# A change to a kernel

A Trainium2 kernel in Tile. Each change is traced through the code before it is run; then its result is given, and at the end why.

## The inputs

From the reference program:

~~~python
kernel_name = 'mk_adj_ffn_d2_adj_256_032f1b'
~~~

The reference program's inputs, by name, type and shape:

~~~text
x: float32 [128, 64, 256]
adj: int32 [128, 64, 64]
L0_gnn_W: float32 [256, 256]
L0_gnn_a: float32 [512, 1]
L0_ffn_router_w: float32 [8, 256]
L0_ffn_w1: float32 [8, 256, 256]
L0_ffn_b1: float32 [8, 256]
L0_ffn_w2: float32 [8, 256, 256]
L0_ffn_b2: float32 [8, 256]
L1_gnn_W: float32 [256, 256]
L1_gnn_a: float32 [512, 1]
L1_ffn_Wg: float32 [256, 8]
L1_ffn_bg: float32 [8]
L1_ffn_bias: float32 [8]
L1_ffn_W1: float32 [8, 256, 512]
L1_ffn_b1: float32 [8, 512]
L1_ffn_W2: float32 [8, 512, 256]
L1_ffn_b2: float32 [8, 256]
~~~

## The kernel

This version passes the check below.

~~~python
from contextlib import ExitStack
import concourse.bass as bass
import concourse.tile as tile
from concourse import mybir
from concourse.masks import make_identity, make_upper_triangular
from concourse._compat import with_exitstack
F32 = mybir.dt.float32
I32 = mybir.dt.int32
AF = mybir.ActivationFunctionType
ALU = mybir.AluOpType
AX = mybir.AxisListType
SP = mybir.EngineType.SP
ORDERED = {SP, mybir.EngineType.PE, mybir.EngineType.DVE, mybir.EngineType.Activation}
P = 128
NG = 64
D = 256
KD = D // P
E = 8
TT = 4
TB = TT * P
NEG_BIG = 9000000000000000.0
LN_EPS = 1e-5
ALPHA = 0.2
SL = 256
ST = SL // P
ROW = [D + 2, D + 4]
META = D
@with_exitstack
def adj_ffn_kernel(
    ctx: ExitStack,
    tc: tile.TileContext,
    x: bass.AP,
    adj: bass.AP,
    gnn_w: list,
    gnn_a: list,
    router: list,
    w1: list,
    b1: list,
    w2: list,
    b2: list,
    bg: bass.AP,
    gbias: bass.AP,
    out: bass.AP,
):
    nc = tc.nc
    N = x.shape[0]
    NT = N // P
    NB = N // TB
    CUT = NB // 2 + 2
    CAP = N + 2 * SL
    SB = 2 * TB // SL
    LAG = 2
    SF = SB * LAG + E - 1
    KS = (2 * LAG + 2) * SB // 2
    HC = [w.shape[2] // P for w in w1]
    O2 = [KD * h * P for h in HC]
    OB2 = [o + h * D for o, h in zip(O2, HC)]
    OB1 = [o + D for o in OB2]
    WC = [o + h for o, h in zip(OB1, HC)]
    const = ctx.enter_context(tc.tile_pool(name="const", bufs=1))
    work = ctx.enter_context(tc.tile_pool(name="work", bufs=3))
    small = ctx.enter_context(tc.tile_pool(name="small", bufs=2))
    slot = ctx.enter_context(tc.tile_pool(name="slot", bufs=2))
    ps_c = ctx.enter_context(tc.tile_pool(name="ps_c", bufs=2, space=bass.MemoryType.PSUM))
    ps_s = ctx.enter_context(tc.tile_pool(name="ps_s", bufs=1, space=bass.MemoryType.PSUM))
    x_t = x.rearrange("(b t p) d -> b p t d", t=TT, p=P)
    adj_t = adj.rearrange("(b t p) j -> b p t j", t=TT, p=P)
    out_t = out.rearrange("(b t p) d -> b p t d", t=TT, p=P)
    def dram(name, shape):
        return nc.dram_tensor(name, shape, F32, kind="Internal").ap()
    lists = [dram(f"lists{l}", (E * CAP + E * SL, ROW[l])) for l in range(2)]
    bcat = [dram(f"bcat{l}", (E, P, D + HC[l])) for l in range(2)]
    mid = dram("mid", (N, D))
    res = [dram(f"res{i}", (2 * N, D)) for i in range(2)]
    mid_t = mid.rearrange("(b t p) d -> b p t d", t=TT, p=P)
    res_t = [r.rearrange("(b t p k) d -> b p t (k d)", t=TT, p=P, k=2) for r in res]
    sums_t = [mid_t, out_t]
    def part(b):
        return int(b >= CUT)
    ident = const.tile([P, P], F32, name="ident")
    make_identity(nc, ident)
    imod = const.tile([P, NG], F32, name="imod")
    nc.gpsimd.tensor_tensor(imod, ident[:, 0:NG], ident[:, NG : 2 * NG], ALU.add)
    same = const.tile([P, P], F32, name="same")
    nc.gpsimd.memset(same, 0.0)
    for g in range(2):
        r = slice(g * NG, (g + 1) * NG)
        nc.gpsimd.memset(same[r, r], 1.0)
    before = const.tile([P, P], F32, name="before")
    make_upper_triangular(nc, before, 1.0, diag=False)
    ones = const.tile([P, P], F32, name="ones")
    nc.gpsimd.memset(ones, 1.0)
    nhalf = const.tile([P, TT], F32, name="nhalf")
    nc.gpsimd.memset(nhalf, -0.5)
    order = const.tile([P, E], F32, name="order")
    eidx = const.tile([P, E + 1], F32, name="eidx")
    start = const.tile([P, E], F32, name="start")
    upto = const.tile([P, E, E], F32, name="upto")
    nc.gpsimd.memset(upto, 0.0)
    for e in range(E):
        nc.gpsimd.memset(order[:, e : e + 1], float(E - e))
        nc.gpsimd.memset(eidx[:, e : e + 1], float(e))
        nc.gpsimd.memset(start[:, e : e + 1], float(e * CAP))
        nc.gpsimd.memset(upto[:, e, 0 : e + 1], 1.0)
    nc.gpsimd.memset(eidx[:, E : E + 1], float(E))
    def counted(name, shape, pattern, base, mult):
        ti = work.tile(shape, I32, tag="adj", name=f"{name}_i")
        nc.gpsimd.iota(ti, pattern=pattern, base=base, channel_multiplier=mult)
        t = const.tile(shape, F32, name=name)
        nc.vector.tensor_copy(t, ti)
        return t
    token2 = counted("token2", [P, NT], [[2 * P, NT]], 0, 2)
    token = counted("token", [P, NT], [[P, NT]], 0, 1)
    place = counted("place", [P, ST], [[P, ST]], 0, 1)
    places = counted("places", [P, SL], [[1, SL]], 0, 0)
    steps = counted("steps", [P, KS], [[SL, KS]], 0, 0)
    snum = counted("snum", [P, SF], [[1, SF]], 0, 0)
    pad = const.tile([P, ST, ROW[1]], F32, name="pad")
    nc.gpsimd.memset(pad, 0.0)
    nc.gpsimd.memset(pad[:, :, META : META + 1], float(2 * N))
    nc.gpsimd.memset(pad[:, :, META + 1 : META + 2], -1.0)
    pT_bd = [const.tile([P, TT, P], F32, name=f"pT_bd{i}") for i in range(3)]
    for t in pT_bd:
        nc.gpsimd.memset(t, 0.0)
    gw = []
    for l in range(2):
        gw.append(const.tile([P, KD, D + 2], F32, name=f"gw{l}"))
        av = const.tile([P, KD, 2], F32, name=f"av{l}")
        nc.sync.dma_start(
            out=gw[l][:, :, 0:D], in_=gnn_w[l].rearrange("(k p) f -> p k f", p=P)
        )
        nc.sync.dma_start(out=av, in_=gnn_a[l])
        wt = work.tile([P, KD, D], F32, tag="xt", name=f"wt{l}", bufs=2)
        for o in range(KD):
            pt = ps_c.tile([P, D], F32, tag="a", name=f"pwt{l}_{o}")
            for k in range(KD):
                nc.tensor.transpose(
                    pt[:, k * P : (k + 1) * P], gw[l][:, k, o * P : (o + 1) * P], ident
                )
            nc.vector.tensor_copy(wt[:, o, :], pt)
        for k in range(KD):
            pa = ps_c.tile([P, 2], F32, tag="a", name=f"pa{l}_{k}")
            for o in range(KD):
                nc.tensor.matmul(
                    pa,
                    lhsT=wt[:, o, k * P : (k + 1) * P],
                    rhs=av[:, o, :],
                    start=(o == 0),
                    stop=(o == KD - 1),
                )
            nc.vector.tensor_copy(gw[l][:, k, D : D + 2], pa)
    rw = []
    for l in range(2):
        t = const.tile([P, KD, E], F32, name=f"rw{l}")
        nc.sync.dma_start(out=t, in_=router[l].rearrange("(k p) e -> p k e", p=P))
        rw.append(t)
    gb2 = const.tile([P, 2, E], F32, name="gb2")
    nc.sync.dma_start(out=gb2[:, 0, :], in_=bg.partition_broadcast(P))
    nc.sync.dma_start(out=gb2[:, 1, :], in_=gbias.partition_broadcast(P))
    def gather_biases(l):
        tb = work.tile([P, E, D + HC[l]], F32, tag="yb", name=f"tb{l}", bufs=2)
        nc.sync.dma_start(
            out=tb[:, :, 0:D],
            in_=b2[l].rearrange("e d -> (e d)").partition_broadcast(P).rearrange(
                "p (e d) -> p e d", e=E
            ),
        )
        nc.sync.dma_start(out=tb[:, :, D : D + HC[l]], in_=b1[l])
        if l == 0:
            nc.vector.tensor_scalar(tb[:, :, 0:D], tb[:, :, 0:D], -2.0, None, ALU.add)
        return tb
    def put_biases(l, tb):
        nc.sync.dma_start(out=bcat[l].rearrange("e p d -> p e d"), in_=tb)
    def ln_stats(xb, name):
        st = small.tile([P, TT, 6], F32, tag="st", name=f"st_{name}")
        mv = small.tile([P, TT, 2], F32, tag="mv", name=f"mv_{name}", bufs=4)
        for t in range(TT):
            nc.vector.bn_stats(st[:, t, :], xb[:, t, :])
            nc.vector.bn_aggr(mv[:, t, :], st[:, t, :])
        ve = small.tile([P, TT], F32, tag="ve", name=f"ve_{name}")
        nc.vector.tensor_scalar(ve, mv[:, :, 1], LN_EPS, None, ALU.add)
        rs = small.tile([P, TT], F32, tag="rs", name=f"rs_{name}", bufs=4)
        nc.gpsimd.tensor_tensor(rs, ve, nhalf, ALU.pow)
        return mv, rs
    def ln_apply(xb, stats, outs, name):
        mv, rs = stats
        nb = small.tile([P, TT], F32, tag="nb", name=f"nb_{name}", bufs=4)
        nc.vector.scalar_tensor_tensor(nb, mv[:, :, 0], -1.0, rs, ALU.mult, ALU.mult)
        for t in range(TT):
            nc.scalar.activation(
                outs(t), xb[:, t, :], AF.Identity, bias=nb[:, t : t + 1], scale=rs[:, t : t + 1]
            )
        return nb
    def transposed(src, tag, ptag, name):
        xt = work.tile([P, KD, TB], F32, tag=tag, name=f"xt_{name}", bufs=2)
        for k in range(KD):
            pt = ps_c.tile([P, TB], F32, tag=ptag, name=f"pt_{name}_{k}")
            for t in range(TT):
                nc.tensor.transpose(
                    pt[:, t * P : (t + 1) * P], src[:, t, k * P : (k + 1) * P], ident
                )
            if k % 2 == 0:
                nc.vector.tensor_copy(xt[:, k, :], pt)
            else:
                nc.scalar.copy(xt[:, k, :], pt)
        return xt
    def attend(l, b, blk):
        name = f"g{l}_{b}"
        xs, yb, ai = blk["in"]
        if l > 0:
            for t in range(TT):
                for k in range(2):
                    nc.vector.scalar_tensor_tensor(
                        xs[:, t, :],
                        yb[:, t, k * D : (k + 1) * D],
                        cs[:, b * TT + t, k : k + 1],
                        xs[:, t, :],
                        ALU.mult,
                        ALU.add,
                    )
        yield
        stats = ln_stats(xs, name)
        m = work.tile([P, TT, NG], F32, tag="cap", name=f"cap_{name}")
        nc.gpsimd.tensor_scalar(m, ai, 0.0, -NEG_BIG, ALU.is_le, ALU.mult)
        yield
        xn = work.tile([P, TT, D], F32, tag="xn", name=f"xn_{name}", bufs=2)
        ln_apply(xs, stats, lambda t: xn[:, t, :], name)
        yield
        xt = transposed(xn, "xt", "a", name)
        yield
        wh = work.tile([P, TT, D + 2], F32, tag="wh", name=f"wh_{name}")
        for t in range(TT):
            pw = ps_c.tile([P, D + 2], F32, tag="a", name=f"pw_{name}_{t}")
            for k in range(KD):
                nc.tensor.matmul(
                    pw,
                    lhsT=xt[:, k, t * P : (t + 1) * P],
                    rhs=gw[l][:, k, :],
                    start=(k == 0),
                    stop=(k == KD - 1),
                )
            nc.scalar.copy(wh[:, t, :], pw)
        yield
        sm2 = work.tile([P, TT, NG], F32, tag="sm2", name=f"sm2_{name}")
        nc.vector.tensor_tensor(
            sm2,
            imod.unsqueeze(1).to_broadcast([P, TT, NG]),
            wh[:, :, D + 1 : D + 2].to_broadcast([P, TT, NG]),
            ALU.mult,
        )
        yield
        pe = ps_c.tile([P, TT, NG], F32, tag="a", name=f"pe_{name}")
        nc.tensor.matmul(pe, lhsT=same, rhs=sm2, start=True, stop=False)
        nc.tensor.matmul(
            pe,
            lhsT=ident,
            rhs=wh[:, :, D : D + 1].to_broadcast([P, TT, NG]),
            start=False,
            stop=True,
        )
        ee = work.tile([P, TT, NG], F32, tag="ee", name=f"ee_{name}")
        if l == 1:
            nc.scalar.copy(ee, pe)
            nc.vector.scalar_tensor_tensor(ee, ee, ALPHA, ee, ALU.mult, ALU.max)
            nc.vector.tensor_tensor(ee, ee, m, ALU.add)
        else:
            nc.vector.tensor_tensor(ee, pe, m, ALU.add)
        mx = small.tile([P, TT], F32, tag="emx", name=f"emx_{name}")
        nc.vector.tensor_reduce(mx, ee, AX.X, ALU.max, negate=True)
        sm = small.tile([P, TT], F32, tag="esm", name=f"esm_{name}")
        for t in range(TT):
            nc.scalar.activation(
                ee[:, t, :], ee[:, t, :], AF.Exp, bias=mx[:, t : t + 1],
                accum_out=sm[:, t : t + 1],
            )
        yield
        rc = small.tile([P, TT], F32, tag="erc", name=f"erc_{name}")
        nc.vector.reciprocal(rc, sm)
        nc.vector.tensor_tensor(ee, ee, rc.unsqueeze(2).to_broadcast([P, TT, NG]), ALU.mult)
        yield
        pp = ps_c.tile([NG, TT, P], F32, tag="a", name=f"pp_{name}")
        for t in range(TT):
            nc.tensor.transpose(pp[:, t, :], ee[:, t, :], ident)
        pT = pT_bd[(NB * l + b + l) % 3]
        nc.vector.tensor_copy(pT[0:NG, :, 0:NG], pp[:, :, 0:NG])
        nc.scalar.copy(pT[NG:P, :, NG:P], pp[:, :, NG:P])
        yield
        po, ex = [], []
        for h in range(TT // 2):
            po.append(ps_c.tile([P, 2, D], F32, tag="a", name=f"po_{name}_{h}"))
            for j in range(2):
                nc.tensor.matmul(
                    po[h][:, j, :],
                    lhsT=pT[:, 2 * h + j, :],
                    rhs=wh[:, 2 * h + j, 0:D],
                    start=True,
                    stop=True,
                )
            ex.append(work.tile([P, 2, D], F32, tag="ex", name=f"ex_{name}_{h}"))
            nc.scalar.activation(ex[h], po[h], AF.Exp)
        yield
        xb = work.tile([P, TT, D], F32, tag="xb", name=f"xb_{name}")
        blk["xb"] = xb
        rs = [slice(2 * h, 2 * h + 2) for h in range(TT // 2)]
        for h, r in enumerate(rs):
            nc.vector.scalar_tensor_tensor(xb[:, r, :], po[h], 0.0, xs[:, r, :], ALU.max, ALU.add)
        yield
        for h, r in enumerate(rs):
            nc.vector.scalar_tensor_tensor(
                xb[:, r, :], ex[h], 1.0, xb[:, r, :], ALU.min, ALU.add
            )
    def largest(lg, name):
        mx = small.tile([P, TT], F32, tag="mx", name=f"mx_{name}", bufs=4)
        nc.vector.tensor_reduce(mx, lg, AX.X, ALU.max)
        eq = small.tile([P, TT, E], F32, tag="eq", name=f"eq_{name}")
        nc.vector.tensor_tensor(
            eq, lg, mx.unsqueeze(2).to_broadcast([P, TT, E]), ALU.is_equal
        )
        nc.vector.tensor_tensor(
            eq, eq, order.unsqueeze(1).to_broadcast([P, TT, E]), ALU.mult
        )
        mo = small.tile([P, TT], F32, tag="mo", name=f"mo_{name}", bufs=4)
        nc.vector.tensor_reduce(mo, eq, AX.X, ALU.max)
        oh = small.tile([P, TT, E], F32, tag="oh", name=f"oh_{name}", bufs=4)
        nc.vector.tensor_tensor(
            oh, eq, mo.unsqueeze(2).to_broadcast([P, TT, E]), ALU.is_equal
        )
        return mx, mo, oh
    cs = const.tile([P, NT, 2], F32, name="cs")
    base = [start, start]
    done = [None, None]
    written = [[], []]
    filled = [[], []]
    summed = []
    def unordered(group, ins, keep=()):
        tc.declare_no_dep(
            ins.ins, group=group, keep=[i.ins for i in keep], reason="different rows"
        )
        tc.add_to_no_dep_group(group, ins.ins)
    def route(l, b, blk):
        name = f"r{l}_{b}"
        xb = blk["xb"]
        stats = ln_stats(xb, name)
        yield
        tn = work.tile([P, TT, ROW[1]], F32, tag="tn", name=f"tn_{name}")
        nb = ln_apply(xb, stats, lambda t: tn[:, t, 0:D], name)
        if l == 0:
            rs1 = small.tile([P, TT], F32, tag="rs1", name=f"rs1_{name}")
            nc.vector.tensor_scalar(rs1, stats[1], 1.0, None, ALU.add)
        yield
        tT = transposed(tn, "tT", "r", name)
        yield
        pl = ps_c.tile([P, TT, E], F32, tag="r", name=f"pl_{name}")
        for t in range(TT):
            for k in range(KD):
                nc.tensor.matmul(
                    pl[:, t, :],
                    lhsT=tT[:, k, t * P : (t + 1) * P],
                    rhs=rw[l][:, k, :],
                    start=(k == 0),
                    stop=(k == KD - 1),
                )
        lg = small.tile([P, TT, E], F32, tag="lg", name=f"lg_{name}")
        if l == 0:
            nc.vector.tensor_copy(lg, pl)
        else:
            nc.vector.tensor_tensor(lg, pl, gb2[:, 0:1, :].to_broadcast([P, TT, E]), ALU.add)
            nc.vector.tensor_tensor(lg, lg, gb2[:, 1:2, :].to_broadcast([P, TT, E]), ALU.add)
        m1, o1, oh1 = largest(lg, f"{name}a")
        if l == 0:
            for t in range(TT):
                nc.scalar.activation(
                    xb[:, t, :], xb[:, t, :], AF.Identity, bias=nb[:, t : t + 1],
                    scale=rs1[:, t : t + 1],
                )
        ins = nc.gpsimd.dma_start(out=sums_t[l][b], in_=xb)
        if l == 1:
            unordered("sums", ins)
            summed.append(ins)
        yield
        l2 = small.tile([P, TT, E], F32, tag="l2", name=f"l2_{name}")
        nc.vector.scalar_tensor_tensor(l2, oh1, -1e30, lg, ALU.mult, ALU.add)
        m2, o2, oh2 = largest(l2, f"{name}b")
        mm = small.tile([P, TT, E], F32, tag="mm", name=f"mm_{name}")
        nc.vector.tensor_tensor(mm, oh1, oh2, ALU.add)
        q = small.tile([P, TT], F32, tag="q", name=f"q_{name}")
        nc.vector.tensor_tensor(q, m2, m1, ALU.subtract)
        yield
        nc.scalar.activation(q, q, AF.Exp)
        yield
        r = slice(b * TT, (b + 1) * TT)
        c1 = small.tile([P, TT], F32, tag="c1", name=f"c1_{name}")
        nc.vector.tensor_scalar(c1, q, 1.0, None, ALU.add)
        nc.vector.tensor_scalar(
            tn[:, :, META + 1 : META + 2], o1.unsqueeze(2), -1.0, float(E), ALU.mult, ALU.add
        )
        if l == 0:
            nc.vector.tensor_copy(tn[:, :, META : META + 1], token2[:, r].unsqueeze(2))
            w1st, w2nd, less = cs[:, r, 0:1], cs[:, r, 1:2], 0.0
        else:
            nc.vector.tensor_copy(tn[:, :, META : META + 1], token[:, r].unsqueeze(2))
            w1st, w2nd, less = tn[:, :, META + 2 : META + 3], tn[:, :, META + 3 : META + 4], 1.0
        nc.vector.reciprocal(w1st, c1.unsqueeze(2))
        nc.vector.scalar_tensor_tensor(
            w2nd, q.unsqueeze(2), less, w1st, ALU.subtract, ALU.mult
        )
        yield
        pn = ps_c.tile([P, 2, TT * E], F32, tag="r", name=f"pn_{name}")
        mf = mm.rearrange("p t e -> p (t e)")
        nc.tensor.matmul(pn[:, 0, :], lhsT=before, rhs=mf, start=True, stop=True)
        nc.tensor.matmul(pn[:, 1, :], lhsT=ones, rhs=mf, start=True, stop=True)
        at = small.tile([P, TT + 1, E], F32, tag="at", name=f"at_{name}", bufs=3)
        nc.vector.tensor_copy(at[:, 0, :], base[l])
        for t in range(TT):
            nc.vector.tensor_tensor(
                at[:, t + 1, :], at[:, t, :], pn[:, 1, t * E : (t + 1) * E], ALU.add
            )
        base[l] = at[:, TT, :]
        ps = small.tile([P, TT, E], F32, tag="ps", name=f"ps_{name}")
        nc.vector.tensor_tensor(
            ps, pn[:, 0, :].rearrange("p (t e) -> p t e", e=E), at[:, 0:TT, :], ALU.add
        )
        pos = small.tile([P, 2, TT], F32, tag="pos", name=f"pos_{name}")
        for k, oh in enumerate((oh1, oh2)):
            nc.vector.tensor_tensor(oh, oh, ps, ALU.mult)
            nc.vector.tensor_reduce(pos[:, k, :], oh, AX.X, ALU.add)
        ix = small.tile([P, 2, TT], I32, tag="ix", name=f"ix_{name}")
        nc.vector.tensor_copy(ix, pos)
        yield
        wr = []
        for t in range(TT):
            for k in range(2):
                ins = nc.gpsimd.indirect_dma_start(
                    out=lists[l],
                    out_offset=bass.IndirectOffsetOnAxis(ap=ix[:, k, t : t + 1], axis=0),
                    in_=tn[:, t, 0 : ROW[l]],
                    in_offset=None,
                )
                unordered(f"lists{l}", ins, keep=filled[l])
                wr.append(ins)
        written[l].append(wr)
        yield
        if b - (CUT if b >= CUT and l == 0 else 0) >= LAG:
            slots.take(l, b, SB, plan(l, f"p{l}_{b}", SB, False))
        if b == NB - 1 or (l == 0 and b == CUT - 1):
            fill_up(l, b)
            slots.take(l, b, SF, plan(l, f"p{l}_{b}r", SF, True), True)
    def fill_up(l, b):
        bi = small.tile([P, E], I32, tag="bi", name=f"bi{l}_{b}")
        nc.vector.tensor_copy(bi, base[l])
        wr = []
        for e in range(E):
            r = nc.values_load(
                bi[0:1, e : e + 1], engines=[SP], min_val=0, max_val=E * CAP - SL,
                skip_runtime_bounds_check_because="a list ends within its room",
            )
            ins = nc.sync.dma_start(
                out=lists[l][bass.ds(r, SL), :].rearrange("(t p) d -> p t d", p=P),
                in_=pad[:, :, 0 : ROW[l]],
            )
            unordered(f"lists{l}", ins)
            wr.append(ins)
        written[l].append(wr)
        filled[l].extend(wr)
    def plan(l, name, n, last):
        if done[l] is None:
            du = small.tile([P, E + 1], F32, tag="du", name=f"du_{name}", bufs=3)
            nc.vector.tensor_scalar(du, eidx, float(CAP // SL), None, ALU.mult)
            done[l] = du
        lf = small.tile([P, E], F32, tag="lf", name=f"lf_{name}")
        nc.vector.scalar_tensor_tensor(lf, done[l][:, 0:E], -float(SL), base[l], ALU.mult, ALU.add)
        gt = small.tile([P, E, KS], F32, tag="gt", name=f"gt_{name}")
        if not last:
            nc.vector.tensor_scalar(lf, lf, float(SL - 1), None, ALU.subtract)
        nc.vector.tensor_tensor(
            gt,
            lf.unsqueeze(2).to_broadcast([P, E, KS]),
            steps.unsqueeze(1).to_broadcast([P, E, KS]),
            ALU.is_gt,
        )
        ns = small.tile([P, E], F32, tag="ns", name=f"ns_{name}")
        nc.vector.tensor_reduce(ns, gt, AX.X, ALU.add)
        cu = small.tile([P, E, E], F32, tag="cu", name=f"cu_{name}")
        nc.vector.tensor_tensor(cu, upto, ns.unsqueeze(1).to_broadcast([P, E, E]), ALU.mult)
        cum = small.tile([P, E], F32, tag="cum", name=f"cum_{name}")
        nc.vector.tensor_reduce(cum, cu, AX.X, ALU.add)
        ge = small.tile([P, SF, E + 1], F32, tag="ge", name=f"ge_{name}")
        nc.vector.tensor_tensor(
            ge[:, 0:n, 0:E],
            cum.unsqueeze(1).to_broadcast([P, n, E]),
            snum[:, 0:n].unsqueeze(2).to_broadcast([P, n, E]),
            ALU.is_le,
        )
        es = small.tile([P, SF], F32, tag="es", name=f"es_{name}", bufs=5)
        nc.vector.tensor_reduce(es[:, 0:n], ge[:, 0:n, 0:E], AX.X, ALU.add)
        pv = small.tile([P, E + 1], F32, tag="pv", name=f"pv_{name}")
        nc.vector.tensor_tensor(pv[:, 0:E], cum, ns, ALU.subtract)
        nc.vector.tensor_scalar(pv[:, E : E + 1], eidx[:, 0:1], float(SB * LAG), None, ALU.add)
        w = small.tile([P, E + 1], F32, tag="w", name=f"w_{name}")
        nc.vector.tensor_tensor(w, done[l], pv, ALU.subtract)
        nc.vector.tensor_tensor(
            ge[:, 0:n, :],
            eidx.unsqueeze(1).to_broadcast([P, n, E + 1]),
            es[:, 0:n].unsqueeze(2).to_broadcast([P, n, E + 1]),
            ALU.is_equal,
        )
        nc.vector.tensor_tensor(
            ge[:, 0:n, :], ge[:, 0:n, :], w.unsqueeze(1).to_broadcast([P, n, E + 1]), ALU.mult
        )
        us = small.tile([P, SF], F32, tag="us", name=f"us_{name}")
        nc.vector.tensor_reduce(us[:, 0:n], ge[:, 0:n, :], AX.X, ALU.add)
        tab = small.tile([P, 2, SF], I32, tag="tab", name=f"tab_{name}", bufs=5)
        nc.vector.tensor_tensor(tab[:, 0, 0:n], us[:, 0:n], snum[:, 0:n], ALU.add)
        nc.vector.tensor_scalar(tab[:, 1, 0:n], es[:, 0:n], float(E - 1), None, ALU.min)
        if last:
            tk = ns
        else:
            tk = small.tile([P, E], F32, tag="tk", name=f"tk_{name}")
            nc.vector.tensor_scalar(tk, pv[:, 0:E], -1.0, float(n), ALU.mult, ALU.add)
            nc.vector.scalar_tensor_tensor(tk, tk, 0.0, ns, ALU.max, ALU.min)
        du = small.tile([P, E + 1], F32, tag="du", name=f"du2_{name}", bufs=3)
        nc.vector.tensor_copy(du[:, E : E + 1], done[l][:, E : E + 1])
        nc.vector.tensor_tensor(du[:, 0:E], done[l][:, 0:E], tk, ALU.add)
        done[l] = du
        if last:
            at = small.tile([P, E], F32, tag="bu", name=f"bu_{name}")
            nc.vector.tensor_scalar(at, du[:, 0:E], float(SL), None, ALU.mult)
            base[l] = at
        return es, tab, sum(written[l], [])
    def fetch(l, name, s, tab, filled):
        u = nc.values_load(
            tab[0:1, 0, s : s + 1], engines=[SP], min_val=0, max_val=(E * CAP + E * SL) // SL - 1,
            skip_runtime_bounds_check_because="the plan's units are within the lists",
        )
        xg = slot.tile([P, ST, ROW[1]], F32, tag="xg", name=f"xg_{name}", bufs=8)
        ins = nc.sync.dma_start(
            out=xg[:, :, 0 : ROW[l]],
            in_=lists[l][bass.ds(u * SL, SL), :].rearrange("(t p) d -> p t d", p=P),
        )
        unordered(f"lists{l}", ins, keep=filled)
        return xg
    class Slots:
        def __init__(self):
            self.all = []
            self.nf = self.nw = self.nx = self.nh = self.ny = 0
            self.limit = 0
            self.ready = None
            self.last = []
        def take(self, l, b, n, plan, rest=False):
            es, tab, ins = plan
            for s in range(n):
                self.all.append(
                    {"l": l, "s": s, "es": es, "tab": tab, "filled": ins,
                     "part": part(b), "sums": list(summed), "rest": rest}
                )
        def fetch(self):
            self.limit = self.nf
            while self.nf < min(len(self.all), self.ny + 8):
                sl = self.all[self.nf]
                sl["xg"] = fetch(sl["l"], f"s{self.nf}", sl["s"], sl["tab"], sl["filled"])
                self.nf += 1
        def weights(self):
            k = self.nw
            self.nw += 1
            sl = self.all[k]
            l = sl["l"]
            e = nc.values_load(
                sl["tab"][0:1, 1, sl["s"] : sl["s"] + 1], engines=[SP], min_val=0, max_val=E - 1,
                skip_runtime_bounds_check_because="the plan's experts are below E",
            )
            wc = slot.tile([P, WC[l]], F32, tag="wc", name=f"wc_s{k}", bufs=4)
            nc.sync.dma_start(
                out=wc[:, 0 : O2[l]].rearrange("p (k f) -> p k f", k=KD),
                in_=w1[l][bass.ds(e, 1), :, :].rearrange("o (k p) f -> p (o k) f", p=P),
            )
            nc.sync.dma_start(
                out=wc[:, O2[l] : OB2[l]].rearrange("p (k f) -> p k f", k=HC[l]),
                in_=w2[l][bass.ds(e, 1), :, :].rearrange("o (k p) f -> p (o k) f", p=P),
            )
            nc.sync.dma_start(
                out=wc[:, OB2[l] : WC[l]],
                in_=bcat[l][bass.ds(e, 1), :, :].rearrange("o p f -> (o p) f"),
            )
            sl["wc"] = wc
        def ahead(self):
            while self.nw < min(self.ny + 4, len(self.all)):
                self.weights()
        def x(self):
            k = self.nx
            if k == min(self.limit, self.nf) or k > self.nh:
                return
            self.nx += 1
            sl = self.all[k]
            self.ahead()
            xg = sl["xg"]
            px = ps_s.tile([P, KD, SL], F32, tag="px", name=f"px_s{k}")
            for c in range(KD):
                for t in range(ST):
                    nc.tensor.transpose(
                        px[:, c, t * P : (t + 1) * P], xg[:, t, c * P : (c + 1) * P], ident
                    )
            xT = slot.tile([P, KD, SL], F32, tag="xT", name=f"xT_s{k}")
            nc.vector.tensor_copy(xT, px)
            to = slot.tile([P, ST], I32, tag="to", name=f"to_s{k}", bufs=8)
            other = xg[:, :, META + 1], sl["es"][:, sl["s"] : sl["s"] + 1]
            if sl["l"] == 0:
                nc.vector.scalar_tensor_tensor(
                    to, *other, xg[:, :, META], ALU.not_equal, ALU.add
                )
            else:
                if sl["rest"]:
                    free = slot.tile([P, ST], F32, tag="free", name=f"free_s{k}")
                    nc.vector.tensor_tensor(free, xg[:, :, META], place, ALU.subtract)
                    le = slot.tile([P, ST, SL], F32, tag="le", name=f"le_s{k}", bufs=1)
                    for t in range(ST):
                        nc.vector.tensor_scalar(
                            le[:, t, :], places, free[:, t : t + 1], None, ALU.is_ge
                        )
                    sl["le"] = le
                else:
                    nc.vector.tensor_copy(to, xg[:, :, META])
                cf = slot.tile([P, ST], F32, tag="cf", name=f"cf_s{k}", bufs=6)
                nc.vector.scalar_tensor_tensor(
                    cf, *other, xg[:, :, META + 3], ALU.not_equal, ALU.mult
                )
                nc.vector.tensor_tensor(cf, cf, xg[:, :, META + 2], ALU.add)
                sl["cf"] = cf
            sl["xT"], sl["to"] = xT, to
        def spare(self, k):
            sl = self.all[k]
            at = sl["xg"][:, :, META]
            le = sl["le"]
            pu = ps_c.tile([P, ST], F32, tag="r", name=f"pu_s{k}")
            for u in range(ST):
                for t in range(ST):
                    nc.tensor.matmul(
                        pu[:, u : u + 1],
                        lhsT=le[:, t, u * P : (u + 1) * P],
                        rhs=ones[:, 0:1],
                        start=(t == 0),
                        stop=(t == ST - 1),
                    )
            ix = slot.tile([P, ST], F32, tag="ix", name=f"ix_s{k}")
            nc.vector.scalar_tensor_tensor(ix, place, -2.0 * N, pu, ALU.add, ALU.add)
            nc.vector.scalar_tensor_tensor(ix, at, 2.0 * N, ix, ALU.is_equal, ALU.mult)
            nc.vector.tensor_tensor(sl["to"], ix, at, ALU.add)
        def h(self):
            k = self.nh
            self.weighted()
            if k == self.nx or k == self.ny + 2:
                return
            self.nh += 1
            sl = self.all[k]
            l = sl["l"]
            wc, xT = sl["wc"], sl["xT"]
            hT = slot.tile([P, HC[l], SL], F32, tag="hT", name=f"hT_s{k}")
            for f in range(0, HC[l], 2):
                ph = ps_s.tile([P, 2, SL], F32, tag="ph", name=f"ph_s{k}_{f}", bufs=2)
                for j in range(2):
                    for c in range(KD):
                        o = c * HC[l] * P + (f + j) * P
                        nc.tensor.matmul(
                            ph[:, j, :],
                            lhsT=wc[:, o : o + P],
                            rhs=xT[:, c, :],
                            start=(c == 0),
                            stop=(c == KD - 1),
                        )
                for j in range(2):
                    nc.scalar.activation(
                        hT[:, f + j, :], ph[:, j, :], AF.Gelu if l == 0 else AF.Relu,
                        bias=wc[:, OB1[l] + f + j : OB1[l] + f + j + 1],
                    )
            sl["hT"] = hT
            if l == 1 and sl["rest"]:
                self.spare(k)
        def y(self):
            k = self.ny
            self.weighted()
            if k == self.nh:
                return
            self.ny += 1
            sl = self.all[k]
            l = sl["l"]
            wc, hT = sl["wc"], sl["hT"]
            py = ps_s.tile([P, ST, D], F32, tag="py", name=f"py_s{k}")
            for t in range(ST):
                for f in range(HC[l]):
                    nc.tensor.matmul(
                        py[:, t, :],
                        lhsT=hT[:, f, t * P : (t + 1) * P],
                        rhs=wc[:, O2[l] + f * D : O2[l] + (f + 1) * D],
                        start=(f == 0),
                        stop=(f == HC[l] - 1),
                    )
            ys = slot.tile([P, ST, D], F32, tag="ys", name=f"ys_s{k}", bufs=4)
            nc.vector.tensor_tensor(
                ys, py, wc[:, OB2[l] : OB1[l]].unsqueeze(1).to_broadcast([P, ST, D]), ALU.add
            )
            sl["ys"] = ys
            for t in range(ST):
                if l == 0:
                    ins = nc.gpsimd.indirect_dma_start(
                        out=res[sl["part"]],
                        out_offset=self.row(sl, t),
                        in_=ys[:, t, :],
                        in_offset=None,
                        bounds_check=2 * N - 1,
                        oob_is_err=False,
                    )
                    unordered(f"res{sl['part']}", ins)
            if l == 1:
                self.ready = k
            self.ahead()
        def row(self, sl, t):
            return bass.IndirectOffsetOnAxis(ap=sl["to"][:, t : t + 1], axis=0)
        def weighted(self):
            k = self.ready
            if k is None:
                return
            self.ready = None
            sl = self.all[k]
            ys, cf = sl["ys"], sl["cf"]
            now = []
            for t in range(ST):
                nc.scalar.activation(
                    ys[:, t, :], ys[:, t, :], AF.Identity, scale=cf[:, t : t + 1]
                )
                ins = nc.gpsimd.indirect_dma_start(
                    out=out,
                    out_offset=self.row(sl, t),
                    in_=ys[:, t, :],
                    in_offset=None,
                    compute_op=ALU.add,
                )
                unordered("sums", ins, keep=self.last + sl["sums"])
                now.append(ins)
            self.last = now
    def load_block(l, b):
        xs = work.tile([P, TT, D], F32, tag="xs", name=f"xs{l}_{b}")
        yb = None
        nc.sync.dma_start(out=xs, in_=(mid_t if l else x_t)[b])
        if l:
            yb = work.tile([P, TT, 2 * D], F32, tag="yb", name=f"yb{l}_{b}", bufs=2)
            nc.sync.dma_start(out=yb, in_=res_t[part(b)][b])
        ai = work.tile([P, TT, NG], I32, tag="adj", name=f"adj{l}_{b}")
        nc.sync.dma_start(out=ai, in_=adj_t[b])
        return xs, yb, ai
    def rest_of_lists(l):
        for e in range(E):
            r = E * CAP + e * SL
            nc.sync.dma_start(
                out=lists[l][r : r + SL, :].rearrange("(t p) d -> p t d", p=P),
                in_=pad[:, :, 0 : ROW[l]],
            )
    tb0 = gather_biases(0)
    ctx.enter_context(tc.manual_schedule(engines=ORDERED))
    slots = Slots()
    blks = [{"l": 0, "b": b} for b in range(NB)] + [{}] + [{"l": 1, "b": b} for b in range(NB)]
    def there(i):
        return 0 <= i < len(blks) and blks[i]
    def load(i):
        if there(i):
            k = blks[i]
            if k["l"]:
                assert all(s["l"] or s["part"] != part(k["b"]) for s in slots.all[slots.ny :])
            k["in"] = load_block(k["l"], k["b"])
            k["a"] = attend(k["l"], k["b"], k)
    def a(i, n=1):
        if there(i):
            for _ in range(n):
                next(blks[i]["a"], None)
    def r(i, n=1):
        if there(i):
            k = blks[i]
            if "r" not in k:
                k["r"] = route(k["l"], k["b"], k)
            for _ in range(n):
                next(k["r"], None)
    h, y, x = slots.h, slots.y, slots.x
    load(0)
    load(1)
    put_biases(0, tb0)
    load(2)
    a(0, 3)
    a(1, 2)
    for t in range(-1, len(blks)):
        n = t + 1
        more = slots.nf - slots.ny > SB or len(slots.all) - slots.ny > SB
        if t >= 0 and t + 3 != NB + 1:
            load(t + 3)
        if t == 1:
            put_biases(1, gather_biases(1))
            rest_of_lists(0)
        if t == 2:
            rest_of_lists(1)
        a(n)
        h()
        x()
        a(n)
        r(t - 1)
        a(n)
        h()
        r(t)
        slots.fetch()
        if more:
            x()
        a(n)
        r(t)
        if t >= 0:
            a(t + 2)
        y()
        a(n)
        (h if more else x)()
        r(t)
        a(n)
        y()
        if t >= 0:
            a(t + 2)
        if more:
            x()
        a(n)
        r(t)
        h()
        a(n)
        if more:
            y()
        x()
        a(n)
        h()
        r(n)
        y()
        a(t + 2)
        r(t)
        r(t)
        y()
        slots.fetch()
        x()
        r(n)
        r(t)
        if t + 3 == NB + 1:
            load(t + 3)
    r(len(blks) - 1)
    slots.fetch()
    h()
    x()
    while slots.ny < len(slots.all):
        h()
        x()
        y()
        slots.fetch()
    slots.weighted()
def kernel(**inputs):
    import numpy as _np
    import concourse.bacc as _bacc
    from concourse.bass_utils import run_bass_kernel_spmd as _run
    a = {n: _np.ascontiguousarray(v) for n, v in inputs.items()}
    def laid(v):
        return _np.ascontiguousarray(v)
    def scores(v):
        return laid(v.reshape(2, KD, P).transpose(2, 1, 0))
    def hidden(v):
        return laid(v.reshape(E, -1, P).transpose(2, 0, 1))
    nc = _bacc.Bacc("TRN2", target_bir_lowering=False, num_devices=1)
    arrays = {}
    def given(name, v):
        arrays[f"in_{name}_dram"] = v
        return nc.dram_tensor(
            f"in_{name}_dram", v.shape, mybir.dt.from_np(v.dtype), kind="ExternalInput"
        ).ap()
    n, g, d = a["x"].shape
    args = [
        given("x", a["x"].reshape(n * g, d)),
        given("adj", a["adj"].reshape(n * g, g)),
        [given(f"gnn_w{l}", a[f"L{l}_gnn_W"]) for l in range(2)],
        [given(f"gnn_a{l}", scores(a[f"L{l}_gnn_a"])) for l in range(2)],
        [given("router0", laid(a["L0_ffn_router_w"].T)), given("router1", a["L1_ffn_Wg"])],
        [given("w1_0", a["L0_ffn_w1"]), given("w1_1", a["L1_ffn_W1"])],
        [given("b1_0", hidden(a["L0_ffn_b1"])), given("b1_1", hidden(a["L1_ffn_b1"]))],
        [given("w2_0", a["L0_ffn_w2"]), given("w2_1", a["L1_ffn_W2"])],
        [given("b2_0", a["L0_ffn_b2"]), given("b2_1", a["L1_ffn_b2"])],
        given("bg", a["L1_ffn_bg"]),
        given("bias", a["L1_ffn_bias"]),
    ]
    out = nc.dram_tensor("out_dram", (n * g, d), F32, kind="ExternalOutput").ap()
    with tile.TileContext(nc) as tc:
        adj_ffn_kernel(tc, *args, out)
    r = _run(nc, [arrays], core_ids=[0])
    return r.results[0]["out_dram"].reshape(n, g, d)
~~~

## The check

Each version is built for the chip and then run in the instruction-level simulator with its race detector on. The run must end, and the outputs must be finite and agree with the reference within bounds. A version can fail by a data race, a semaphore race, a deadlock, NaN or inf, wrong values, a read of memory that it has not written, or a refusal by the build. The simulator fills memory that was never written with NaN and refuses most reads of bytes that still belong to an earlier tile. Tile gives a tile its slot at its first write; tiles of one tag take their slots in the order in which the code first writes them, while other ready work may be reordered; a deadlock over slots is found when the kernel is built.

## Change 1, to the kernel above

~~~diff
--- before.py
+++ after.py
@@ -49,6 +49,7 @@
     CUT = NB // 2 + 2
     CAP = N + 2 * SL
     SB = 2 * TB // SL
+    FIRST = 3
     LAG = 2
     SF = SB * LAG + E - 1
     KS = (2 * LAG + 2) * SB // 2
@@ -77,6 +78,7 @@
     sums_t = [mid_t, out_t]
     def part(b):
         return int(b >= CUT)
+    ctx.enter_context(tc.manual_schedule(engines=ORDERED))
     ident = const.tile([P, P], F32, name="ident")
     make_identity(nc, ident)
     imod = const.tile([P, NG], F32, name="imod")
@@ -86,12 +88,12 @@
     for g in range(2):
         r = slice(g * NG, (g + 1) * NG)
         nc.gpsimd.memset(same[r, r], 1.0)
+    nhalf = const.tile([P, TT], F32, name="nhalf")
+    nc.gpsimd.memset(nhalf, -0.5)
     before = const.tile([P, P], F32, name="before")
     make_upper_triangular(nc, before, 1.0, diag=False)
     ones = const.tile([P, P], F32, name="ones")
     nc.gpsimd.memset(ones, 1.0)
-    nhalf = const.tile([P, TT], F32, name="nhalf")
-    nc.gpsimd.memset(nhalf, -0.5)
     order = const.tile([P, E], F32, name="order")
     eidx = const.tile([P, E + 1], F32, name="eidx")
     start = const.tile([P, E], F32, name="start")
@@ -103,18 +105,6 @@
         nc.gpsimd.memset(start[:, e : e + 1], float(e * CAP))
         nc.gpsimd.memset(upto[:, e, 0 : e + 1], 1.0)
     nc.gpsimd.memset(eidx[:, E : E + 1], float(E))
-    def counted(name, shape, pattern, base, mult):
-        ti = work.tile(shape, I32, tag="adj", name=f"{name}_i")
-        nc.gpsimd.iota(ti, pattern=pattern, base=base, channel_multiplier=mult)
-        t = const.tile(shape, F32, name=name)
-        nc.vector.tensor_copy(t, ti)
-        return t
-    token2 = counted("token2", [P, NT], [[2 * P, NT]], 0, 2)
-    token = counted("token", [P, NT], [[P, NT]], 0, 1)
-    place = counted("place", [P, ST], [[P, ST]], 0, 1)
-    places = counted("places", [P, SL], [[1, SL]], 0, 0)
-    steps = counted("steps", [P, KS], [[SL, KS]], 0, 0)
-    snum = counted("snum", [P, SF], [[1, SF]], 0, 0)
     pad = const.tile([P, ST, ROW[1]], F32, name="pad")
     nc.gpsimd.memset(pad, 0.0)
     nc.gpsimd.memset(pad[:, :, META : META + 1], float(2 * N))
@@ -122,14 +112,15 @@
     pT_bd = [const.tile([P, TT, P], F32, name=f"pT_bd{i}") for i in range(3)]
     for t in pT_bd:
         nc.gpsimd.memset(t, 0.0)
-    gw = []
-    for l in range(2):
+    gw, av = [], []
+    def load_gw(l):
         gw.append(const.tile([P, KD, D + 2], F32, name=f"gw{l}"))
-        av = const.tile([P, KD, 2], F32, name=f"av{l}")
+        av.append(const.tile([P, KD, 2], F32, name=f"av{l}"))
         nc.sync.dma_start(
             out=gw[l][:, :, 0:D], in_=gnn_w[l].rearrange("(k p) f -> p k f", p=P)
         )
-        nc.sync.dma_start(out=av, in_=gnn_a[l])
+        nc.sync.dma_start(out=av[l], in_=gnn_a[l])
+    def make_gw(l):
         wt = work.tile([P, KD, D], F32, tag="xt", name=f"wt{l}", bufs=2)
         for o in range(KD):
             pt = ps_c.tile([P, D], F32, tag="a", name=f"pwt{l}_{o}")
@@ -137,26 +128,31 @@
                 nc.tensor.transpose(
                     pt[:, k * P : (k + 1) * P], gw[l][:, k, o * P : (o + 1) * P], ident
                 )
-            nc.vector.tensor_copy(wt[:, o, :], pt)
+            nc.scalar.copy(wt[:, o, :], pt)
         for k in range(KD):
             pa = ps_c.tile([P, 2], F32, tag="a", name=f"pa{l}_{k}")
             for o in range(KD):
                 nc.tensor.matmul(
                     pa,
                     lhsT=wt[:, o, k * P : (k + 1) * P],
-                    rhs=av[:, o, :],
+                    rhs=av[l][:, o, :],
                     start=(o == 0),
                     stop=(o == KD - 1),
                 )
-            nc.vector.tensor_copy(gw[l][:, k, D : D + 2], pa)
-    rw = []
-    for l in range(2):
-        t = const.tile([P, KD, E], F32, name=f"rw{l}")
-        nc.sync.dma_start(out=t, in_=router[l].rearrange("(k p) e -> p k e", p=P))
-        rw.append(t)
+            nc.scalar.copy(gw[l][:, k, D : D + 2], pa)
+    rw = [const.tile([P, KD, E], F32, name=f"rw{l}") for l in range(2)]
     gb2 = const.tile([P, 2, E], F32, name="gb2")
-    nc.sync.dma_start(out=gb2[:, 0, :], in_=bg.partition_broadcast(P))
-    nc.sync.dma_start(out=gb2[:, 1, :], in_=gbias.partition_broadcast(P))
+    def load_router():
+        for l in range(2):
+            nc.sync.dma_start(out=rw[l], in_=router[l].rearrange("(k p) e -> p k e", p=P))
+        nc.sync.dma_start(out=gb2[:, 0, :], in_=bg.partition_broadcast(P))
+        nc.sync.dma_start(out=gb2[:, 1, :], in_=gbias.partition_broadcast(P))
+    def counted(name, shape, pattern, base, mult):
+        ti = work.tile(shape, I32, tag="cap", name=f"{name}_i")
+        nc.gpsimd.iota(ti, pattern=pattern, base=base, channel_multiplier=mult)
+        t = const.tile(shape, F32, name=name)
+        nc.vector.tensor_copy(t, ti)
+        return t
     def gather_biases(l):
         tb = work.tile([P, E, D + HC[l]], F32, tag="yb", name=f"tb{l}", bufs=2)
         nc.sync.dma_start(
@@ -191,7 +187,7 @@
                 outs(t), xb[:, t, :], AF.Identity, bias=nb[:, t : t + 1], scale=rs[:, t : t + 1]
             )
         return nb
-    def transposed(src, tag, ptag, name):
+    def transposed(src, tag, ptag, name, both):
         xt = work.tile([P, KD, TB], F32, tag=tag, name=f"xt_{name}", bufs=2)
         for k in range(KD):
             pt = ps_c.tile([P, TB], F32, tag=ptag, name=f"pt_{name}_{k}")
@@ -199,7 +195,7 @@
                 nc.tensor.transpose(
                     pt[:, t * P : (t + 1) * P], src[:, t, k * P : (k + 1) * P], ident
                 )
-            if k % 2 == 0:
+            if k % 2 == 0 and not both:
                 nc.vector.tensor_copy(xt[:, k, :], pt)
             else:
                 nc.scalar.copy(xt[:, k, :], pt)
@@ -226,7 +222,7 @@
         xn = work.tile([P, TT, D], F32, tag="xn", name=f"xn_{name}", bufs=2)
         ln_apply(xs, stats, lambda t: xn[:, t, :], name)
         yield
-        xt = transposed(xn, "xt", "a", name)
+        xt = transposed(xn, "xt", "a", name, l == 0 and b < FIRST)
         yield
         wh = work.tile([P, TT, D + 2], F32, tag="wh", name=f"wh_{name}")
         for t in range(TT):
@@ -348,7 +344,7 @@
             rs1 = small.tile([P, TT], F32, tag="rs1", name=f"rs1_{name}")
             nc.vector.tensor_scalar(rs1, stats[1], 1.0, None, ALU.add)
         yield
-        tT = transposed(tn, "tT", "r", name)
+        tT = transposed(tn, "tT", "r", name, l == 0 and b < FIRST)
         yield
         pl = ps_c.tile([P, TT, E], F32, tag="r", name=f"pl_{name}")
         for t in range(TT):
@@ -736,10 +732,12 @@
                 unordered("sums", ins, keep=self.last + sl["sums"])
                 now.append(ins)
             self.last = now
-    def load_block(l, b):
+    def load_block(l, b, first=None):
         xs = work.tile([P, TT, D], F32, tag="xs", name=f"xs{l}_{b}")
         yb = None
         nc.sync.dma_start(out=xs, in_=(mid_t if l else x_t)[b])
+        if first:
+            first()
         if l:
             yb = work.tile([P, TT, 2 * D], F32, tag="yb", name=f"yb{l}_{b}", bufs=2)
             nc.sync.dma_start(out=yb, in_=res_t[part(b)][b])
@@ -753,18 +751,16 @@
                 out=lists[l][r : r + SL, :].rearrange("(t p) d -> p t d", p=P),
                 in_=pad[:, :, 0 : ROW[l]],
             )
-    tb0 = gather_biases(0)
-    ctx.enter_context(tc.manual_schedule(engines=ORDERED))
     slots = Slots()
     blks = [{"l": 0, "b": b} for b in range(NB)] + [{}] + [{"l": 1, "b": b} for b in range(NB)]
     def there(i):
         return 0 <= i < len(blks) and blks[i]
-    def load(i):
+    def load(i, first=None):
         if there(i):
             k = blks[i]
             if k["l"]:
                 assert all(s["l"] or s["part"] != part(k["b"]) for s in slots.all[slots.ny :])
-            k["in"] = load_block(k["l"], k["b"])
+            k["in"] = load_block(k["l"], k["b"], first)
             k["a"] = attend(k["l"], k["b"], k)
     def a(i, n=1):
         if there(i):
@@ -778,21 +774,54 @@
             for _ in range(n):
                 next(k["r"], None)
     h, y, x = slots.h, slots.y, slots.x
-    load(0)
+    load(0, lambda: load_gw(0))
     load(1)
-    put_biases(0, tb0)
     load(2)
-    a(0, 3)
+    load_router()
+    a(0, 2)
+    make_gw(0)
+    a(0)
     a(1, 2)
-    for t in range(-1, len(blks)):
+    token2 = counted("token2", [P, NT], [[2 * P, NT]], 0, 2)
+    token = counted("token", [P, NT], [[P, NT]], 0, 1)
+    place = counted("place", [P, ST], [[P, ST]], 0, 1)
+    att = lambda b: [(a, b)] * 9 + [(a, b, 2), (a, b)]
+    chains = [
+        (0, att(0)[3:] + [(r, 0)] * 10),
+        (1, att(1)[2:] + [(r, 1)] * 10),
+        (2, att(2) + [(r, 2)] * 10),
+        (11, att(FIRST) + [(r, FIRST)] * 2),
+        (20, [(a, FIRST + 1)] * 3),
+    ]
+    turn = 0
+    while any(c for _, c in chains):
+        for first, chain in chains:
+            if turn >= first and chain:
+                stage, *what = chain.pop(0)
+                stage(*what)
+        if turn == 2:
+            places = counted("places", [P, SL], [[1, SL]], 0, 0)
+            steps = counted("steps", [P, KS], [[SL, KS]], 0, 0)
+            snum = counted("snum", [P, SF], [[1, SF]], 0, 0)
+            tb0 = gather_biases(0)
+        if turn == 5:
+            put_biases(0, tb0)
+            load_gw(1)
+        if turn in (8, 10, 12):
+            load(FIRST + (turn - 8) // 2)
+        if turn == 11:
+            make_gw(1)
+        turn += 1
+    slots.fetch()
+    for t in range(FIRST, len(blks)):
         n = t + 1
         more = slots.nf - slots.ny > SB or len(slots.all) - slots.ny > SB
-        if t >= 0 and t + 3 != NB + 1:
+        if t + 3 != NB + 1:
             load(t + 3)
-        if t == 1:
+        if t == FIRST:
             put_biases(1, gather_biases(1))
             rest_of_lists(0)
-        if t == 2:
+        if t == FIRST + 1:
             rest_of_lists(1)
         a(n)
         h()
@@ -807,16 +836,14 @@
             x()
         a(n)
         r(t)
-        if t >= 0:
-            a(t + 2)
+        a(t + 2)
         y()
         a(n)
         (h if more else x)()
         r(t)
         a(n)
         y()
-        if t >= 0:
-            a(t + 2)
+        a(t + 2)
         if more:
             x()
         a(n)
~~~

### Trace

1. Hunks in order.
- `FIRST = 3` added.
- `manual_schedule(engines=ORDERED)` moves above the constants, so all setup on SP, PE, DVE and Activation keeps code order.
- The `nhalf` memset moves up.
- `counted` moves down and its tag goes from "adj" to "cap"; its six calls are split before and inside a new warm-up loop.
- Weight setup becomes `load_gw(l)`/`make_gw(l)`, with `av` a list and evacuation on ScalarE. Router loads become `load_router()`.
- `transposed` gets `both`. `load_block`/`load` get `first`.
- `gather_biases(0)` moves to turn 2 and `put_biases(0)` to turn 5.
- The loops t=-1..2 become `chains`, then one `slots.fetch()`, then t from FIRST.
- `put_biases(1, …)` and `rest_of_lists(0)` move to t=3, `rest_of_lists(1)` to t=4.

2. Do the chains run each generator the right number of times? `attend` has 12 stages; the tenth holds `po`/`ex`, the eleventh the first `xb` write, the twelfth the last. `att` gives 9 single calls, one double (10 and 11), one single: 12. Block 0 had `a(0, 2)` and `a(0)`, so `att(0)[3:]` starts at stage 4. Block 1 had `a(1, 2)`, so `[2:]` starts at 3. `route` has 10 stages and 10 calls. Block 3 gets all of `attend` plus two route stages; block 4 gets stages 1 to 3. The old loop entering t=3 had the same state, except that block 2's tenth route stage was pending for `r(t-1)`. That call is now `next(…, None)` on a finished generator and does nothing. Counts agree.

3. Stage times. Block 0: stage 4 at turn 0, 7 at 3, 9 at 5, 10+11 at 6, 12 at 7, route 8 to 17. Block 1: stage 3 at turn 1, 7 at 5, 10+11 at 8, 12 at 9, route 10 to 19. Block 2: stage 1 at turn 2, 7 at 8, 10+11 at 11, 12 at 12, route 13 to 22. Block 3: 11 to 21, route 22 and 23. Block 4: 20 to 22.

4. PSUM tag "a" has 2 slots, and `po` takes both. Could another chain's matmul fall between the `po` writes and the DVE reads, making in-order DVE wait on itself? The pair `(a, b, 2)` emits stages 10 and 11 with nothing between them, so the reads `ALU.max, ALU.add` precede any other "a" tile. Every other "a" and "r" tile (`pt`, `pw`, `pe`, `pp`, `pl`, `pn`, `pu`, `pwt`, `pa`) is evacuated in its own step.

5. SBUF tags with long lives.
- `xs` (3): xs3 loads at turn 8, xs0's last read is at turn 6; xs4 at 10 against xs1 at 8; xs5 at 12 against xs2 at 11; xs6 at t=3 against xs3 at 20.
- `xb` (3): blocks 0, 1, 2 at turns 6, 8, 11; block 0's leaves by DMA at 11, block 3 starts at 20.
- `ex` (3, two per block): block 0 ends at 7, block 1 starts at 8 and ends at 9, block 2 starts at 11.
- `wh` (3): 1–6, 3–8, 5–11, next at 15.
- `tn` (3): 9–16, 11–18, 14–21, next at 23.
- `oh` (4): block 0's pair ends at 15, block 1's exists from 13/14, block 2's first at 16.
- `mm` (2): 12–15, 14–17, then 17.
- `rs1` (2): 9–11, 11–13, 14–16.
- `xt` (2): wt0, xt0, xt1, xt2, wt1, xt3, each consumed before the second successor.
No chain needs a slot whose release is later on an ordered engine.

6. The "cap" tag, 3 slots, is tighter. First writes go m0, m1, token2_i, token_i, place_i, places_i, steps_i, snum_i, m2. m0 is last read by `nc.vector.tensor_tensor(ee, pe, m, ALU.add)` at turn 3, m1 at turn 5. Is token_i stuck behind m0? `tensor_copy(t, ti)` for token comes earlier on DVE than turn 3, so a strict rotation onto m0's slot would be a cycle. Slots, however, come from a free pool: once the copy of token2_i finishes, its slot is free and token_i takes it. place_i, and the three at turn 2, pass through the same slot one after another. At turn 3 chain 0 emits m0's last read before chain 2 emits m2; m2 can take the third slot anyway. No cycle under a free pool. The largest counted tile is `places`, 256 × 4 = 1024 bytes, equal to `m`.

7. Names before first read. `token2` is read at route stage 7 (turn 14), made before turn 0. `steps` and `snum` are read by the plan at turn 22, made at turn 2. `load_gw(0)` runs in `load(0)`, before `make_gw(0)` and before `wh` at turn 1. `load_gw(1)` at turn 5 precedes `make_gw(1)` at 11. `rw` is loaded before route. The closures read these names when called.

8. `nc.scalar.copy(gw[l][:, k, D : D + 2], pa)` reads fp32 PSUM and writes SBUF. The PSUM page lets ScalarE read PSUM, so the operands are legal.

9. The new early `slots.fetch()` reads `lists[0]` before `rest_of_lists(0)` at t=3 writes the tail. Can it read unwritten rows? One plan exists, from block 2 with n = SB = 2·512/256 = 4. Entries by then: 3·512·2 = 3072 over 8 experts. The plan takes full units only, `lf` reduced by SL−1. Remainders total at most 8·255 = 2040, so full units number at least (3072−2040)/256, that is at least 5. All four slots therefore have e < E, and no tail unit is chosen. The fetch keeps `sum(written[l], [])`, which includes block 2's scatters from turn 21. The rows read are written and waited for.

10. `rest_of_lists(0)` now follows those reads. Its DMAs are not in group "lists0", so the tracker orders them after the fetches and scatters, and the group's later fetches and scatters after them. Later plans that pick tail units fetch after t=3.

11. Slots start earlier. At t=3 `limit` is 0 at the first `x()`, then 4 after the in-loop fetch, so x, h and y advance up to a few steps sooner. The guards `k > self.nh`, `k == self.ny + 2` and `self.ny + 8` still bound xT, hT and xg, and `ahead()` bounds wc at 4. The first weights read `bcat[0]`, put at turn 5. `bcat[1]` is put at t=3, long before layer 1. The `assert` on parts only becomes easier.

12. Order of `base[0]`: stage 8 at turns 15, 17 and 20, in block order. Scatters go at 16, 18 and 21. Positions stay consistent.

13. SP order: `gather_biases(0)` waits on no other engine; `put_biases(0)` waits on the DVE add of turn 2; `load(3)` to `load(5)` wait on earlier reads. The `values_load` of the early fetch waits on the plan, which needs no later SP work. "yb" (2) holds tb0, then tb1.

14. Forecast: no fault found. The riskiest new access is the fetch ahead of `rest_of_lists(0)`, closed by the full-unit count of `float(SL - 1)` in `plan`. The remaining risk is a slot deadlock on "cap", should slots rotate instead of coming from a free pool. A pass is expected.

Verdict before the run: it passes the check (chance of passing: 83 in 100).

### Result

The version passed the check.

## Why change 1 passed

A near version deadlocked:

~~~text
DeadlockException: Deadlock detected!
Tile xs0_4_505 (needed by I-506, InstDMACopy from kernel.py::738) is waiting for a slot of tag 'xs' of pool 'work' (bufs=3); all of that tag's slots are held by xs0_1_155, xs0_2_159, xs0_3_463.
Tile pe_g0_2_451 (needed by I-452, InstMatmult from kernel.py::249) is waiting for a slot of tag 'a' of pool 'ps_c' (bufs=2); all of that tag's slots are held by po_g0_1_0_441, po_g0_1_1_446.
If the tiles on a line above must be live at the same time, raise bufs= for their tag or give some of them another tag.
  line 910, in kernel: with tile.TileContext(nc) as tc:
~~~

From that version to this one:

~~~diff
--- before.py
+++ after.py
@@ -786,15 +786,18 @@
     token = counted("token", [P, NT], [[P, NT]], 0, 1)
     place = counted("place", [P, ST], [[P, ST]], 0, 1)
-    chains = [(2 * b, [(a, b)] * (9 if b == 0 else 10) + [(r, b)] * 10) for b in range(FIRST)]
-    chains[1] = (1, chains[1][1])
-    chains[2] = (2, [(a, 2)] * 2 + chains[2][1])
-    chains.append((11, [(a, FIRST)] * 12 + [(r, FIRST)] * 2))
-    chains.append((20, [(a, FIRST + 1)] * 3))
+    att = lambda b: [(a, b)] * 9 + [(a, b, 2), (a, b)]
+    chains = [
+        (0, att(0)[3:] + [(r, 0)] * 10),
+        (1, att(1)[2:] + [(r, 1)] * 10),
+        (2, att(2) + [(r, 2)] * 10),
+        (11, att(FIRST) + [(r, FIRST)] * 2),
+        (20, [(a, FIRST + 1)] * 3),
+    ]
     turn = 0
     while any(c for _, c in chains):
         for first, chain in chains:
             if turn >= first and chain:
-                stage, b = chain.pop(0)
-                stage(b)
+                stage, *what = chain.pop(0)
+                stage(*what)
         if turn == 2:
             places = counted("places", [P, SL], [[1, SL]], 0, 0)
~~~

The easiest place to break is the two-slot PSUM tag "a". Stage 10 of `attend` fills both slots with `po`. They are freed only after stage 11's DVE reads, `nc.vector.scalar_tensor_tensor(xb[:, r, :], po[h], 0.0, xs[:, r, :], ALU.max, ALU.add)`. PE and DVE run in code order under `manual_schedule(engines=ORDERED)`. A matmul into a third "a" tile emitted between those stages needs a slot that only a later step frees.

The passing version emits stages 10 and 11 together: `[(a, b)] * 9 + [(a, b, 2), (a, b)]`. The near version called `a` once per turn. By its chain starts, block 1 reached stage 10 at turn 8, and block 2 ran stage 7 (`pe`) later in that same turn, before block 1's stage 11 at turn 9.

The message shows this: `pe_g0_2_451` waits while `po_g0_1_0_441` and `po_g0_1_1_446` hold both slots. The DVE add that reads `pe` is emitted ahead of block 1's `po` reads, so ordered DVE likely waits on itself. The `xs0_4_505` line likely follows from it, since `xs0_1_155` is still needed by that stage 11.

The rule comes from code (bufs=2, ordering) and message. The near version's build gave no program.

On a chip. No chip run of this version is shown, and a pass in the simulator leaves that open.

The trace in hindsight. The forecast was right. Step 4 decided it, naming the `po` pair and `(a, b, 2)`. Step 3's turns hold for block 1: stage 10 falls at turn 8, where block 2 is at stage 7.

False: step 5, the `wh` range "5–11" for block 2. `wh` is first written in stage 5, which block 2 reaches at turn 6 (stage 1 at turn 2), so the range is 6–11; nothing else changes, since the next `wh` is at 15. The `xs` turns of step 5 recount: `xs` is last read in stage 11, so xs0 at 6, xs1 at 8 and xs2 at 11 are right.

Step 6 rested on a free pool for "cap"; the pass settles that doubt for the build. Step 9's count recounts: 3072 entries, at most 2040 left over, at least 5 full units.

To carry over. When interleaving software-pipelined stages on ordered engines, check that no stage of another chain writes a PSUM tag while one chain holds all its slots across a stage boundary, if the reads that free those slots depend on or are emitted behind work on their engine that needs the new tile.
